# Pacing of the row-gather batches on the Pool queue: how each batch waits for the one before it

A Trainium2 kernel in raw Bass, reviewed for correctness before it was run.

## The reference

~~~python
import numpy as np
import jax
import jax.numpy as jnp
def _softmax(x, axis=-1):
    return jax.nn.softmax(x, axis=axis)
def _gelu(x):
    return jax.nn.gelu(x, approximate=True)
def _silu(x):
    return jax.nn.silu(x)
def _sigmoid(x):
    return jax.nn.sigmoid(x)
def _layernorm(x, axis=-1, eps=1e-05):
    m = jnp.mean(x, axis=axis, keepdims=True)
    v = jnp.var(x, axis=axis, keepdims=True)
    return (x - m) / jnp.sqrt(v + eps)
def _scatter_add(tgt, idx, src, axis=0):
    return tgt.at[idx].add(src)
def _segment_sum(src, seg, n):
    return jax.ops.segment_sum(src, seg, n)
kernel_name = 'mk_gnn_preln_d4_gnn_r8_c6eebd'
def setup_inputs(seed: int=0):
    np.random.seed(seed)
    _w = jnp.asarray
    def _rec_inputs():
        import jax
        import jax.numpy as jnp
        _gk = jax.random.key(seed)
        x = -0.000202 + 1 * jax.random.normal(jax.random.fold_in(_gk, 1), (12500, 64), jnp.float32)
        src = jax.random.randint(jax.random.fold_in(_gk, 2), (200000,), 0, 12500, jnp.int32)
        dst = jnp.minimum((12500 * jax.random.uniform(jax.random.fold_in(_gk, 3), (200000,)) ** 2.0).astype(jnp.int32), 99999)
        _o = jnp.argsort(dst, stable=True)
        src = src[_o]
        dst = dst[_o]
        edge_type_4 = jax.random.randint(jax.random.fold_in(_gk, 13), (200000,), 0, 4, jnp.int32)
        edge_weight = jax.random.uniform(jax.random.fold_in(_gk, 14), (200000,), jnp.float32, 0.0, 0.999999)
        return (x, src, dst, edge_type_4, edge_weight)
    x, src, dst, edge_type_4, edge_weight = _rec_inputs()
    def _L0_gnn_setup():
        import jax, jax.numpy as jnp
        import numpy as np
        N_NODES = 12500
        N_EDGES = 200000
        DIM = 64
        key = jax.random.key(seed)
        ks = jax.random.split(key, 5)
        x = jax.random.normal(ks[0], (N_NODES, DIM), dtype=jnp.float32)
        edge_index = jax.random.randint(ks[1], (2, N_EDGES), 0, N_NODES, dtype=jnp.int64)
        scale = 1.0 / np.sqrt(DIM)
        W1 = jax.random.normal(ks[2], (DIM, DIM), dtype=jnp.float32) * scale
        b1 = jnp.zeros((DIM,), dtype=jnp.float32)
        W2 = jax.random.normal(ks[3], (DIM, DIM), dtype=jnp.float32) * scale
        b2 = jnp.zeros((DIM,), dtype=jnp.float32)
        return {'x': x, 'edge_index': edge_index, 'W1': W1, 'b1': b1, 'W2': W2, 'b2': b2}
    _L0_gnn_all = _L0_gnn_setup()
    _L0_gnn_in = {k: v for k, v in _L0_gnn_all.items() if k in ('W1', 'b1', 'W2', 'b2')}
    del _L0_gnn_all
    def _L1_gnn_setup():
        import jax, jax.numpy as jnp
        import numpy as np
        N = 6250
        E = 100000
        H = 64
        K = 4
        STEPS = 4
        def _gru_cell(a, feat, w_ih, w_hh, b_ih, b_hh):
            gi = a @ w_ih.T + b_ih
            gh = feat @ w_hh.T + b_hh
            i_r, i_z, i_n = jnp.split(gi, 3, axis=-1)
            h_r, h_z, h_n = jnp.split(gh, 3, axis=-1)
            r = jax.nn.sigmoid(i_r + h_r)
            z = jax.nn.sigmoid(i_z + h_z)
            n = jnp.tanh(i_n + r * h_n)
            return (1.0 - z) * n + z * feat
        key = jax.random.key(seed)
        ks = jax.random.split(key, 10)
        s = 0.05
        return {'h': jax.random.normal(ks[0], (N, H), jnp.float32), 'W': jax.random.normal(ks[1], (K, H, H), jnp.float32) * s, 'b': jax.random.normal(ks[2], (K, H), jnp.float32) * s, 'w_ih': jax.random.normal(ks[3], (3 * H, H), jnp.float32) * s, 'w_hh': jax.random.normal(ks[4], (3 * H, H), jnp.float32) * s, 'b_ih': jax.random.normal(ks[5], (3 * H,), jnp.float32) * s, 'b_hh': jax.random.normal(ks[6], (3 * H,), jnp.float32) * s, 'src': jax.random.randint(ks[7], (E,), 0, N, dtype=jnp.int32), 'dst': jax.random.randint(ks[8], (E,), 0, N, dtype=jnp.int32), 'etypes': jax.random.randint(ks[9], (E,), 0, K, dtype=jnp.int32)}
    _L1_gnn_all = _L1_gnn_setup()
    _L1_gnn_in = {k: v for k, v in _L1_gnn_all.items() if k in ('W', 'b', 'w_ih', 'w_hh', 'b_ih', 'b_hh')}
    del _L1_gnn_all
    def _L2_gnn_setup():
        import jax, jax.numpy as jnp
        import numpy as np
        N_NODES = 12500
        N_EDGES = 156250
        DIM = 64
        def _gcn_norm(edge_index, num_nodes):
            loop = jnp.arange(num_nodes, dtype=edge_index.dtype)
            row = jnp.concatenate([edge_index[0], loop])
            col = jnp.concatenate([edge_index[1], loop])
            w = jnp.ones(row.shape[0], dtype=jnp.float32)
            deg = jax.ops.segment_sum(w, col, num_segments=num_nodes)
            dinv = jnp.where(deg > 0, jax.lax.rsqrt(deg), 0.0)
            norm = dinv[row] * dinv[col]
            return (row, col, norm)
        def _gcn_conv(h, row, col, norm, W, b, num_nodes):
            h = h @ W
            msg = h[row] * norm[:, None]
            out = jax.ops.segment_sum(msg, col, num_segments=num_nodes)
            return out + b
        key = jax.random.key(seed)
        ks = jax.random.split(key, 7)
        x = jax.random.normal(ks[0], (N_NODES, DIM), dtype=jnp.float32)
        edge_index = jax.random.randint(ks[1], (2, N_EDGES), 0, N_NODES, dtype=jnp.int64)
        edge_weight = jax.random.uniform(ks[2], (N_EDGES,), dtype=jnp.float32)
        s = 1.0 / np.sqrt(DIM)
        W1 = jax.random.uniform(ks[3], (DIM, DIM), dtype=jnp.float32, minval=-s, maxval=s)
        b1 = jnp.zeros((DIM,), dtype=jnp.float32)
        W2 = jax.random.uniform(ks[4], (DIM, DIM), dtype=jnp.float32, minval=-s, maxval=s)
        b2 = jnp.zeros((DIM,), dtype=jnp.float32)
        return {'x': x, 'edge_index': edge_index, 'edge_weight': edge_weight, 'W1': W1, 'b1': b1, 'W2': W2, 'b2': b2}
    _L2_gnn_all = _L2_gnn_setup()
    _L2_gnn_in = {k: v for k, v in _L2_gnn_all.items() if k in ('W1', 'b1', 'W2', 'b2')}
    del _L2_gnn_all
    def _L3_gnn_setup():
        import jax, jax.numpy as jnp
        import numpy as np
        NEG_SLOPE = 0.3
        BN_EPS = 1e-05
        key = jax.random.key(seed)
        k1, k2, k3, k4 = jax.random.split(key, 4)
        N, E, IN_DIM, OUT_DIM = (6250, 100000, 64, 64)
        feature = jax.random.normal(k1, (N, IN_DIM), dtype=jnp.float32)
        edge_index = jax.random.randint(k2, (2, E), 0, N, dtype=jnp.int64)
        lim = 1.0 / np.sqrt(2 * IN_DIM)
        W = jax.random.uniform(k3, (OUT_DIM, 2 * IN_DIM), minval=-lim, maxval=lim, dtype=jnp.float32)
        b = jax.random.uniform(k4, (OUT_DIM,), minval=-lim, maxval=lim, dtype=jnp.float32)
        gamma = jnp.ones((OUT_DIM,), dtype=jnp.float32)
        beta = jnp.zeros((OUT_DIM,), dtype=jnp.float32)
        return {'feature': feature, 'edge_index': edge_index, 'W': W, 'b': b, 'gamma': gamma, 'beta': beta}
    _L3_gnn_all = _L3_gnn_setup()
    _L3_gnn_in = {k: v for k, v in _L3_gnn_all.items() if k in ('W', 'b', 'gamma', 'beta')}
    del _L3_gnn_all
    return {'x': x, 'src': src, 'dst': dst, 'edge_type_4': edge_type_4, 'edge_weight': edge_weight, 'L0_gnn_W1': _L0_gnn_in['W1'], 'L0_gnn_b1': _L0_gnn_in['b1'], 'L0_gnn_W2': _L0_gnn_in['W2'], 'L0_gnn_b2': _L0_gnn_in['b2'], 'L1_gnn_W': _L1_gnn_in['W'], 'L1_gnn_b': _L1_gnn_in['b'], 'L1_gnn_w_ih': _L1_gnn_in['w_ih'], 'L1_gnn_w_hh': _L1_gnn_in['w_hh'], 'L1_gnn_b_ih': _L1_gnn_in['b_ih'], 'L1_gnn_b_hh': _L1_gnn_in['b_hh'], 'L2_gnn_W1': _L2_gnn_in['W1'], 'L2_gnn_b1': _L2_gnn_in['b1'], 'L2_gnn_W2': _L2_gnn_in['W2'], 'L2_gnn_b2': _L2_gnn_in['b2'], 'L3_gnn_W': _L3_gnn_in['W'], 'L3_gnn_b': _L3_gnn_in['b'], 'L3_gnn_gamma': _L3_gnn_in['gamma'], 'L3_gnn_beta': _L3_gnn_in['beta']}
def reference(x, src, dst, edge_type_4, edge_weight, L0_gnn_W1, L0_gnn_b1, L0_gnn_W2, L0_gnn_b2, L1_gnn_W, L1_gnn_b, L1_gnn_w_ih, L1_gnn_w_hh, L1_gnn_b_ih, L1_gnn_b_hh, L2_gnn_W1, L2_gnn_b1, L2_gnn_W2, L2_gnn_b2, L3_gnn_W, L3_gnn_b, L3_gnn_gamma, L3_gnn_beta):
    import jax
    import jax.numpy as jnp
    def _L0_gnn_ref(x, edge_index, W1, b1, W2, b2):
        import jax, jax.numpy as jnp
        import numpy as np
        N_NODES = 12500
        N_EDGES = 200000
        DIM = 64
        src, dst = (edge_index[0], edge_index[1])
        msg = jax.nn.relu(x[src])
        agg = jax.ops.segment_sum(msg, dst, num_segments=x.shape[0])
        h = (1.0 + 0.0) * x + agg
        h = jax.nn.relu(h @ W1 + b1) @ W2 + b2
        return jax.nn.relu(h)
    def _L1_gnn_ref(h, W, b, w_ih, w_hh, b_ih, b_hh, src, dst, etypes):
        import jax, jax.numpy as jnp
        import numpy as np
        N = 6250
        E = 100000
        H = 64
        K = 4
        STEPS = 4
        def _gru_cell(a, feat, w_ih, w_hh, b_ih, b_hh):
            gi = a @ w_ih.T + b_ih
            gh = feat @ w_hh.T + b_hh
            i_r, i_z, i_n = jnp.split(gi, 3, axis=-1)
            h_r, h_z, h_n = jnp.split(gh, 3, axis=-1)
            r = jax.nn.sigmoid(i_r + h_r)
            z = jax.nn.sigmoid(i_z + h_z)
            n = jnp.tanh(i_n + r * h_n)
            return (1.0 - z) * n + z * feat
        num_nodes = h.shape[0]
        def step(feat, _):
            transformed = jnp.einsum('nd,khd->knh', feat, W) + b[:, None, :]
            msgs = transformed[etypes, src]
            a = jax.ops.segment_sum(msgs, dst, num_segments=num_nodes)
            feat = _gru_cell(a, feat, w_ih, w_hh, b_ih, b_hh)
            return (feat, None)
        feat, _ = jax.lax.scan(step, h, None, length=STEPS)
        return feat
    def _L2_gnn_ref(x, edge_index, edge_weight, W1, b1, W2, b2):
        import jax, jax.numpy as jnp
        import numpy as np
        N_NODES = 12500
        N_EDGES = 156250
        DIM = 64
        def _gcn_norm(edge_index, num_nodes):
            loop = jnp.arange(num_nodes, dtype=edge_index.dtype)
            row = jnp.concatenate([edge_index[0], loop])
            col = jnp.concatenate([edge_index[1], loop])
            w = jnp.ones(row.shape[0], dtype=jnp.float32)
            deg = jax.ops.segment_sum(w, col, num_segments=num_nodes)
            dinv = jnp.where(deg > 0, jax.lax.rsqrt(deg), 0.0)
            norm = dinv[row] * dinv[col]
            return (row, col, norm)
        def _gcn_conv(h, row, col, norm, W, b, num_nodes):
            h = h @ W
            msg = h[row] * norm[:, None]
            out = jax.ops.segment_sum(msg, col, num_segments=num_nodes)
            return out + b
        n = x.shape[0]
        row, col, norm = _gcn_norm(edge_index, n)
        h = _gcn_conv(x, row, col, norm, W1, b1, n)
        h = jax.nn.relu(h)
        out = _gcn_conv(h, row, col, norm, W2, b2, n)
        return out
    def _L3_gnn_ref(feature, edge_index, W, b, gamma, beta):
        import jax, jax.numpy as jnp
        import numpy as np
        NEG_SLOPE = 0.3
        BN_EPS = 1e-05
        N = feature.shape[0]
        src, dst = (edge_index[0], edge_index[1])
        x_i = feature[dst]
        x_j = feature[src]
        msg_in = jnp.concatenate([x_i, x_j - x_i], axis=-1)
        h = msg_in @ W.T + b
        mean = jnp.mean(h, axis=0)
        var = jnp.var(h, axis=0)
        h = (h - mean) * jax.lax.rsqrt(var + BN_EPS) * gamma + beta
        h = jnp.where(h >= 0, h, NEG_SLOPE * h)
        summed = jax.ops.segment_sum(h, dst, num_segments=N)
        counts = jax.ops.segment_sum(jnp.ones((h.shape[0],), h.dtype), dst, num_segments=N)
        return summed / jnp.maximum(counts, 1.0)[:, None]
    edge_index = jnp.stack([src, dst])
    h = jnp.maximum(_layernorm(x, axis=-1), 0.0)
    x = x + _L0_gnn_ref(h, edge_index, L0_gnn_W1, L0_gnn_b1, L0_gnn_W2, L0_gnn_b2)
    h = jnp.maximum(_layernorm(x, axis=-1), 0.0)
    x = x + _L1_gnn_ref(h, L1_gnn_W, L1_gnn_b, L1_gnn_w_ih, L1_gnn_w_hh, L1_gnn_b_ih, L1_gnn_b_hh, src, dst, edge_type_4)
    h = jnp.maximum(_layernorm(x, axis=-1), 0.0)
    x = x + _L2_gnn_ref(h, edge_index, edge_weight, L2_gnn_W1, L2_gnn_b1, L2_gnn_W2, L2_gnn_b2)
    h = jnp.maximum(_layernorm(x, axis=-1), 0.0)
    x = x + _L3_gnn_ref(h, edge_index, L3_gnn_W, L3_gnn_b, L3_gnn_gamma, L3_gnn_beta)
    return x
_drawn_inputs = setup_inputs
def setup_inputs(seed=0):
    import zlib
    import numpy as np
    out = dict(_drawn_inputs(seed))
    spreads = {'L0_gnn_b1': (0.0, 0.8),
     'L0_gnn_b2': (0.0, 0.8),
     'L2_gnn_b1': (0.0, 0.8),
     'L2_gnn_b2': (0.0, 0.613),
     'L3_gnn_gamma': (1.0, 0.6),
     'L3_gnn_beta': (0.0, 0.8)}
    factors = {'L1_gnn_w_hh': 4.212,
     'L1_gnn_b_ih': 8.0,
     'L1_gnn_b_hh': 8.0,
     'L2_gnn_W1': 2.731,
     'L3_gnn_b': 64.0,
     'L1_gnn_b': 2.875}
    for name, (base, spread) in spreads.items():
        noise = np.random.default_rng([zlib.crc32(name.encode()), seed]).standard_normal(out[name].shape)
        drawn = base * np.exp(spread * noise) if base else spread * noise
        out[name] = jnp.asarray(drawn.astype(out[name].dtype))
    for name, factor in factors.items():
        out[name] = (out[name] * factor).astype(out[name].dtype)
    return out
~~~

## The kernel before

This version passed the check below.

Parts that the change does not touch are left out, as marked.

~~~python
import math
from contextlib import ExitStack
import concourse.bass as bass
from concourse import mybir
F32 = mybir.dt.float32
I32 = mybir.dt.int32
BF16 = mybir.dt.bfloat16
ALU = mybir.AluOpType
ACT = mybir.ActivationFunctionType
AX_X = mybir.AxisListType.X
P = 128
N = 12500
E = 200000
D = 64
TYPES = 4
STEPS = 4
SLOPE = 0.3
EPS = 1e-5
CH = 2
NB = -(-N // P)
NBX = NB + 2 * CH
NCH = NB // CH
ROWS = -(-E // P)
VISITS = ROWS - 1 + NB
VT = -(-VISITS // P)
GRP = 10
HALF = GRP // 2
PITCH = D + 1
BANK = 512
GROUPS = VISITS // GRP
SPAN = GROUPS // 2
SLOTS = SPAN + NCH
RING = 30
RING_ROWS = RING * GRP
BATCHES = -(-ROWS // GRP)
ODD_BATCHES = BATCHES // 2
IN_ROWS = [ROWS - ODD_BATCHES * GRP, ODD_BATCHES * GRP]
REACH = (GRP - 1 + NB - 1) // GRP + 1
BY_GRP = (6554, 16)
BY_SPAN = (3277, 16)
BY_RING = (874, 18)
GIN, GATED, MIXED, CONV, LAST, EDGE = 0, (1, 2, 3), 4, 5, 6, 7
WRITES_SUMS = {GIN: 0, 1: 0, 2: 0, 3: 0, MIXED: 4, CONV: 1}
SUMS_AT = [1]
for _n in range(EDGE):
    SUMS_AT.append(SUMS_AT[-1] + GROUPS + (SLOTS if _n in WRITES_SUMS else 0))
STAT_CH = 14
STAT = -(-GROUPS // STAT_CH) * STAT_CH
QUADS = -(-GRP // 4)
LPG = 4 * QUADS
CHUNK_AT, FREE_AT, LAST_AT, APART_AT = 256, 512, 768, 800
LOADS = 21
S_MEAN, S_VAR, S_ROOT, S_SCALE, S_MIDST, S_TMP, S_SIGN = range(7)
HOLD = 4
TINY = 1e-20
PIECES = [(0, 42), (42, 74), (74, 92), (92, 98)]
FAR = 1 << 20
assert (GROUPS - 6) % HOLD == 0
assert PIECES[-1][1] == NB == 3 * 6 + 2 * ((GROUPS - 6) // HOLD)
assert GROUPS * GRP == VISITS and 2 * SPAN == GROUPS and SPAN % 2 == 1 and SLOTS % 2 == 0
assert NCH * CH == NB and BATCHES % 2 == 1 and RING % 2 == 0
assert all((k * BY_GRP[0]) >> BY_GRP[1] == k // GRP for k in range(ROWS + NB + 2 * GRP))
assert all((k * BY_SPAN[0]) >> BY_SPAN[1] == k // (2 * GRP) for k in range(VISITS))
assert all((k * BY_RING[0]) >> BY_RING[1] == k // RING_ROWS for k in range(ROWS))
def gnn_kernel(nc, x, dst_rows, src_cols, type_cols, row_ends, batch_ends, L0_W1, L0_b1, L0_W2, L0_b2, L1_Wt, L1_b,
               L1_wih, L1_whh, L1_bih, L1_bhh, L2_W1, L2_b1, L2_W2, L2_b2, L3_Wt, L3_b, L3_gamma, L3_beta, out):
    def dram(name, shape, dt):
        return nc.dram_tensor(name, shape, dt).ap()
# ... lines 69 to 78 left out
    with ExitStack() as ctx:
        def sb(name, shape, dt=F32):
            return ctx.enter_context(nc.sbuf_tensor(name, shape, dt))
        def sem(name):
            return ctx.enter_context(nc.semaphore(name))
# ... lines 84 to 89 left out
        ps = ctx.enter_context(nc.psum_tensor("ps", [P, 8 * BANK], F32))
        RINGF = sb("RINGF", [P, RING_ROWS * PITCH])
        A = sb("A", [P, NBX * P])
        DLOC = sb("DLOC", [P, VT * P])
        IDX = sb("IDX", [P, VT * P], I32)
        IDX4 = sb("IDX4", [P, VT * P], I32)
        LISTS = sb("LISTS", [P, GROUPS * LPG], I32)
        OH = sb("OH", [P, 2, GRP, P])
        TEMP = sb("TEMP", [P, 4736])
        ZERO = sb("ZERO", [1, BANK], BF16)
        CNT = sb("CNT", [P, NBX])
        DINV = sb("DINV", [P, NBX])
        SA = sb("SA", [P, NBX])
        SB = sb("SB", [P, NBX])
        IDENT = sb("IDENT", [P, P])
        IOTAR = sb("IOTAR", [P, P])
        VIS = sb("VIS", [P, VT])
        BND = sb("BND", [P, NB])
        ENDS = sb("ENDS", [P, VT], I32)
        ENDF = sb("ENDF", [P, VT])
        CNTB = sb("CNTB", [P, NB])
        TS = sb("TS", [P, NB])
        IOB = sb("IOB", [P, NB])
        BJ = sb("BJ", [P, VT])
        BJ128 = sb("BJ128", [P, VT])
        TJF = sb("TJF", [P, VT])
        TJ = sb("TJ", [P, VT], I32)
        BT = sb("BT", [VT, P], I32)
        WHEN = sb("WHEN", [P, 2, NCH], I32)
        TWICE = sb("TWICE", [P, NCH])
        TURN = sb("TURN", [P, NCH], I32)
        HITS = sb("HITS", [P, 2, NCH])
        DUE = sb("DUE", [P, 2])
        LASTROW = sb("LASTROW", [P, BATCHES], I32)
        ONES = sb("ONES", [P, P])
        NONE = sb("NONE", [P, CH, D])
        XS = sb("XS", [P, 2, CH, D])
        XIN = sb("XIN", [P, 2, CH, D])
        EPSC = sb("EPSC", [P, 1])
        WG = sb("WG", [P, 4 * D])
        BG = sb("BG", [1, 2, 4 * D])
        BG3 = sb("BG3", [PITCH, CH * 4 * D], BF16)
        ONE16 = sb("ONE16", [PITCH, P], BF16)
        WT = sb("WT", [PITCH, TYPES * D])
# ... lines 134 to 139 left out
        BC = sb("BC", [P, 5, D])
        ST = sb("ST", [P, 7, D])
        Af = A[:, :]
        A3 = Af.rearrange("p (b f) -> p b f", f=P)
        SUMS, FEAT = A3[:, 0:NB, 0:D], A3[:, 0:NB, D:P]
# ... lines 145 to 147 left out
        FIRST, CHUNK, FREE, LASTS, APART = (MORE[:, at:at + n] for at, n in (
            (0, GROUPS), (CHUNK_AT, SLOTS), (FREE_AT, BATCHES), (LAST_AT, 2), (APART_AT, SLOTS // 2)))
        PICK = cut(TEMP, 0, [2, CH, P])
        XG = cut(TEMP, 512, [2, CH * P])
        XT = cut(TEMP[0:PITCH, :], 1024, [2, CH * P])
        R1 = cut(TEMP[0:PITCH, :], 1536, [2, CH * P])
        RZ = cut(TEMP, 2048, [2, CH, P])
        NN = cut(TEMP, 2560, [2, CH, D])
        NEXT = cut(TEMP, 2816, [2, CH, D])
        DZ = cut(TEMP, 3072, [CH, D])
        CEN = cut(TEMP, 3200, [2, CH, D])
        SQ = cut(TEMP, 3456, [CH, D])
        TW = cut(TEMP, 3584, [2, CH * TYPES * D])
        LN = cut(TEMP, 4608, [2, 4, CH])
        OHf = OH[:, :, :, :].rearrange("p a u e -> p (a u e)")
        BELOW = cut(TEMP, 0, [NB, VT])
        EB = OHf[:, 0:VT * P].bitcast(I32).rearrange("p (g e) -> p g e", g=VT)
        DL16 = OHf[:, VT * P:VT * P + VT * P // 2].bitcast(BF16).rearrange("p (g e) -> p g e", g=VT)
        DVIS = cut(TEMP, 0, [VT, P])
        LOW = RINGF[:, NB * D:NB * D + VT * P].bitcast(I32)
        BLK = TEMP[0:1, 0:VT * P].bitcast(I32)
        VROW = TEMP[0:1, VT * P:VT * P + VISITS].bitcast(I32).rearrange("a (g u) -> a g u", u=GRP)
        KTMP = OHf[0:1, 0:VISITS].bitcast(I32).rearrange("a (g u) -> a g u", u=GRP)
        MASK = IDX4[:, :].bitcast(F32)
        AT = SLOT1
        OTS = cut(TEMP, 0, [2, GRP, P])
        DROW = TEMP[:, 2 * GRP * P:3 * GRP * P].bitcast(BF16).rearrange("p (h u e) -> p h u e", h=2, u=GRP)
        TOTALS = cut(TEMP, 3 * GRP * P, [2, P])
        JOINED, SQUARED = (OHf[:, k * 2 * GRP * D:(k + 1) * 2 * GRP * D].rearrange(
            "p (h u f) -> p h u f", h=2, u=GRP) for k in range(2))
        LOADED, ACTED, REST = (cut(RINGF, k * HOLD * GRP * D, [HOLD, GRP, D]) for k in range(3))
        MOVED = cut(RINGF, 14 * GRP * D + NB * D, [2, GRP, D])
        LOW16 = RINGF[:, 12 * GRP * D:14 * GRP * D].bitcast(BF16).rearrange("p (k u f) -> p k u f", k=HOLD, u=GRP)
        X3 = cut(RINGF, 14 * GRP * D, [NB, D])
        HIGH16, MID16 = (t.rearrange("p k u f -> p (k u f)").bitcast(BF16).rearrange(
            "p (k u f w) -> p k u f w", k=HOLD, u=GRP, w=2)[:, :, :, :, 1] for t in (ACTED, REST))
        SHORT = TEMP[:, 1536:1536 + GRP * P].bitcast(BF16).rearrange("p (h u e) -> p h u e", h=2, u=GRP)
        OH16 = OHf.bitcast(BF16).rearrange("p (k u e) -> p k u e", k=HOLD, u=GRP)
        def bank(k):
            return ps[:, k * BANK:(k + 1) * BANK]
        places = ps[:, 0:4 * BANK].rearrange("p (h a c) -> p h a c", h=2, a=2)
        ps_g = places[:, :, :, 0:HALF * PITCH].rearrange("p h a (u f) -> p h a u f", u=HALF)
        ps_u = places[:, :, :, 0:HALF * D].rearrange("p h a (u f) -> p h a u f", u=HALF)
        ps_ramp = [bank(2 * h)[:, BANK - P:BANK] for h in range(2)]
        ps_t, ps_t2 = bank(4)[:, 0:CH * P], bank(4)[:, CH * P:]
        ps_gate = [bank(5 + k).rearrange("p (c f) -> p c f", c=CH) for k in range(2)]
        ps_hid = [bank(5 + k)[0:D, 0:CH * P] for k in range(2)]
        ps_x = [bank(5 + k)[:, CH * P:CH * P + CH * D].rearrange("p (c f) -> p c f", c=CH) for k in range(2)]
        ps_b = [bank(5 + k)[:, 0:D] for k in range(2)]
        ps_type = bank(7).rearrange("p (c f) -> p c f", c=CH)
        ps_conv = bank(7)[:, 0:CH * D].rearrange("p (c f) -> p c f", c=CH)
        ps_vu = bank(7)[:, 0:CH * P].rearrange("p (c f) -> p c f", c=CH)
        ps_stat = [bank(4 + w)[:, 0:2 * STAT] for w in range(2)]
        ps_lane = bank(7)[:, 0:1]
        ps_mid = bank(6)[:, 0:D]
        ends_in, x_in, w_in, typ_in, more_in = sems("ends_in", "x_in", "w_in", "typ_in", "more_in")
        iota_done, vnum_set, dve_done, below, totals, rows_known, rows_in = sems(
            "iota_done", "vnum_set", "dve_done", "below", "totals", "rows_known", "rows_in")
        cols_done, turned, tabled, blk_out, blk_in, loc_set, dloc_cast, dloc_out, due_set, due_turned = sems(
            "cols_done", "turned", "tabled", "blk_out", "blk_in", "loc_set", "dloc_cast", "dloc_out", "due_set",
            "due_turned")
        centred, squared, varred, rooted, normed, idx_set, table_out = sems(
            "centred", "squared", "varred", "rooted", "normed", "idx_set", "table_out")
        pool_go = sem("pool_go")
        weights_set, root_deg, more_clear, at_in = sems("weights_set", "root_deg", "more_clear", "at_in")
        rows_gated = sems("rows_gated0", "rows_gated1")
        rows_other = sems("rows_other0", "rows_other1")
        onehot = sems("onehot0", "onehot1")
        batch_in, ring_free, product, sums, table_ready = sems(
            "batch_in", "ring_free", "product", "sums", "table_ready")
        s_picked, s_turned, s_copied, s_gated = sems("s_picked", "s_turned", "s_copied", "s_gated")
        s_relu, s_hidden, s_sig, s_pre, s_tanh, s_mix = sems(
            "s_relu", "s_hidden", "s_sig", "s_pre", "s_tanh", "s_mix")
        s_xs, s_sum, s_cen, s_sq, s_root, s_rstd, s_feat = sems(
            "s_xs", "s_sum", "s_cen", "s_sq", "s_root", "s_rstd", "s_feat")
        s_turned2, s_copied2, s_made, s_typed, s_conv = sems(
            "s_turned2", "s_copied2", "s_made", "s_typed", "s_conv")
        sent = sems("sent0", "sent1")
        x_come, x_out = sems("x_come0", "x_come1"), sems("x_out0", "x_out1")
        x3_in, x_held = sems("x3_in", "x_held")
        kept_out, short_out, drow_in = (sems(f"{n}0", f"{n}1") for n in ("kept_out", "short_out", "drow_in"))
        kept_in, short_in = (sems(*(f"{n}{k}" for k in range(HOLD))) for n in ("kept_in", "short_in"))
        short_set = sem("short_set")
        stat_wide, stat_sum, stat_var, stat_root, mask_set = sems(
            "stat_wide", "stat_sum", "stat_var", "stat_root", "mask_set")
        e_turned, e_picked, e_joined, e_squared, e_counted = (
            sem(f"e_{n}") for n in ("turned", "picked", "joined", "squared", "counted"))
        e_moved, e_acted, e_rest, e_low, e_product, e_added = (
            sem(f"e_{n}") for n in ("moved", "acted", "rest", "low", "product", "added"))
        e_zeroed, e_weighed = sems("e_zeroed", "e_weighed")
        result, stored = sems("result", "stored")
        block = ctx.enter_context(nc.Block())
        def rows_of(n):
            return (rows_gated, n - 1) if 1 <= n <= STEPS else (rows_other, max(0, n - STEPS))
        def positions(eng, span, *stages):
            for p in range(SLOTS + max(lag for lag, _ in stages)):
                if p < SPAN:
                    span(p)
                for lag, stage in stages:
                    if 0 <= p - lag < SLOTS:
                        stage(p - lag, (p - lag) % 2, (p - lag) // 2, p >= SPAN)
        def groups_in_fours(body):
            def of(eng):
                for g in range(GROUPS):
                    body(g, g % 2, g % HOLD, g // 2, g // HOLD)
            return of
        def later(v, least=1):
            return not isinstance(v, int) or v >= least
        def group_cols(t, g):
            return t[:, bass.ds(g * GRP, GRP)]
        def chunk_of(t, c):
            return t[:, bass.ds(c, CH), :]
        def by_block(table, width):
            return table.rearrange("(p b t) f -> p b (t f)", p=P, b=NBX, t=width // D)
        @block.sync
        def _(sp):
            sp.dma_start(ENDS[:, :], row_ends).then_inc(ends_in, 16)
            sp.dma_start(X0, x[:, 0:NB, :]).then_inc(x_in, 16)
            sp.dma_start(IDX[:, :], src_cols).then_inc(typ_in, 16)
            sp.dma_start(IDX4[:, :], type_cols).then_inc(typ_in, 16)
            loads = [(W01[:, :], L0_W1), (B01[:, :], L0_b1.rearrange("(p a) -> p a", a=1)),
                     (W02[0:D, :], L0_W2), (W02[D:D + 1, :], L0_b2.rearrange("(a n) -> a n", a=1)),
                     (WT[0:D, :], L1_Wt), (WT[D:D + 1, :], L1_b),
                     (WG[0:D, 0:3 * D], L1_wih), (WG[D:P, 0:2 * D], L1_whh[:, 0:2 * D]),
                     (WG[D:P, 3 * D:4 * D], L1_whh[:, 2 * D:3 * D]),
                     (BG[:, 0, 0:3 * D], L1_bih), (BG[:, 1, 0:2 * D], L1_bhh[:, 0:2 * D]),
                     (BG[:, 1, 3 * D:4 * D], L1_bhh[:, 2 * D:3 * D]),
                     (W2[:, 0, :], L2_W1), (W2[:, 1, :], L2_W2),
                     (W3A[:, :], L3_Wt[0:D, :]), (W3[:, 0, :], L3_Wt[D:P, :])]
            loads += [(BC[:, k, :], r.partition_broadcast(P)) for k, r in
                      enumerate((L2_b1, L2_b2, L3_b, L3_gamma, L3_beta))]
            assert len(loads) == LOADS
            for o, i in loads:
                sp.dma_start(o, i).then_inc(w_in, 16)
            sp.wait_ge(more_clear, 1)
            sp.dma_start(FREE, batch_ends).then_inc(more_in, 16)
            sp.wait_ge(normed, 1)
            sp.dma_start(by_block(tab_gin, D), A3[:, :, 0:D]).then_inc(table_out, 16)
            sp.wait_ge(dloc_cast, 1)
            sp.dma_start(dloc_dram.rearrange("(g p) e -> p g e", p=P), DL16).then_inc(dloc_out, 16)
            sp.wait_ge(tabled, 2)
            sp.dma_start(blk_dram, BT[:, :]).then_inc(blk_out, 16)
            sp.wait_ge(blk_out, 16)
            sp.dma_start(BLK, blk_dram.rearrange("g (a e) -> a (g e)", a=1)).then_inc(blk_in, 16)
            sp.wait_ge(loc_set, 1)
            for n in range(EDGE):
                rows, turn = rows_of(n)
                def come(h, count):
                    sp.wait_ge(rows[h], turn * (16 * IN_ROWS[h]) + count * 16)
                    sp.sem_inc(batch_in, 1)
                def free(b):
                    groups = sp.value_load(FREE[:, bass.ds(b - RING, 1)], min_val=1, max_val=GROUPS)
                    sp.wait_ge(product, n * GROUPS + groups)
                    sp.sem_inc(ring_free, 1)
                for i in range(0, RING // 2 - 1):
                    for h in range(2):
                        come(h, i * GRP + GRP)
                for i in range(RING // 2 - 1, ODD_BATCHES - 1):
                    for h in range(2):
                        come(h, i * GRP + GRP)
                        free(2 * i + h + 2)
                come(0, ODD_BATCHES * GRP)
                free(BATCHES - 1)
                come(1, IN_ROWS[1])
                come(0, IN_ROWS[0])
                for h in range(2):
                    count = sp.value_load(LASTS[:, h:h + 1], min_val=16, max_val=8 * SLOTS)
                    sp.wait_ge(sent[h], n * (8 * SLOTS) + count)
                    sp.sem_inc(table_ready, 1)
                if n == GIN:
                    sp.dma_start(AT.rearrange("a (g u) -> a g u", u=LPG)[:, :, 0:GRP],
                                 blk_dram.rearrange("g (a e) -> a (g e)", a=1)[:, 0:VISITS].rearrange(
                                     "a (g u) -> a g u", u=GRP)).then_inc(at_in, 16)
            def load_row(g, h):
                sp.dma_start(DROW[:, h, :, :].rearrange("p u e -> p (u e)"),
                             dloc_dram[bass.ds(g * GRP, GRP), :].rearrange("u e -> (u e)").partition_broadcast(P)
                             ).then_inc(drow_in[h], 16)
            def keep(g, h):
                sp.wait_ge(e_joined, g + 1)
                sp.dma_start(kept[:, bass.ds(g * GRP, GRP), :], JOINED[:, h, :, :]).then_inc(kept_out[h], 16)
            def load_and_keep(g, h):
                sp.wait_ge(e_turned, g - 1)
                load_row(g, h)
                keep(g - 2, h)
            for h in range(2):
                sp.wait_ge(sent[h], EDGE * (8 * SLOTS))
            for h in range(2):
                load_row(h, h)
            for i in range(1, SPAN):
                for h in range(2):
                    load_and_keep(2 * i + h, h)
            for h in range(2):
                keep(GROUPS - 2 + h, h)
            def load_back(g, k):
                sp.dma_start(LOADED[:, k, :, :], kept[:, bass.ds(g * GRP, GRP), :]).then_inc(kept_in[k], 16)
            def load_group(g, h, k, i, q):
                if later(g, HOLD):
                    sp.wait_ge(e_moved, g - HOLD + 1)
                    load_back(g, k)
            for g in range(HOLD):
                sp.wait_ge(kept_out[g % 2], (g // 2 + 1) * 16)
                load_back(g, g)
            for h in range(2):
                sp.wait_ge(kept_out[h], SPAN * 16)
            for h in range(2):
                sp.wait_ge(x_out[h], SLOTS * 16)
            sp.dma_start(X3, x_last[:, 0:NB, :]).then_inc(x3_in, 16)
            groups_in_fours(load_group)(sp)
            for k, (first, last) in enumerate(PIECES):
                sp.wait_ge(result, k + 1)
                sp.dma_start(out[:, first:last, :], X3[:, first:last, :]).then_inc(stored, 16)
            sp.wait_ge(stored, 16 * len(PIECES))
        @block.gpsimd
        def _(pool):
            kw = dict(allow_small_or_imprecise_dtypes=True)
            nc.gpsimd.iota(IOTAR[:, :], [[1, P]], base=0, channel_multiplier=0, **kw).then_inc(iota_done, 1)
            nc.gpsimd.iota(VIS[:, :], [[P, VT]], base=0, channel_multiplier=1, **kw).then_inc(iota_done, 1)
            nc.gpsimd.iota(BND[:, :], [[P, NB]], base=P, channel_multiplier=0, **kw).then_inc(iota_done, 1)
            nc.gpsimd.iota(IOB[:, :], [[1, NB]], base=1, channel_multiplier=0, **kw).then_inc(iota_done, 1)
            nc.gpsimd.iota(VROW, [[GRP, GROUPS], [1, GRP]], base=0, channel_multiplier=0).then_inc(vnum_set, 1)
            nc.gpsimd.iota(TWICE[:, :], [[CH, NCH]], base=-CH * NCH, channel_multiplier=0, **kw).then_inc(vnum_set, 1)
            nc.gpsimd.iota(TURN[:, :], [[1, NCH]], base=0, channel_multiplier=0).then_inc(vnum_set, 1)
            nc.gpsimd.iota(LASTROW[:, :], [[GRP, BATCHES]], base=GRP - 1, channel_multiplier=0).then_inc(vnum_set, 1)
            pool.wait_ge(rows_known, 1)
            for g in range(VT):
                nc.gpsimd.indirect_dma_start(
                    out=EB[:, g, :], out_offset=None, in_=dst_rows,
                    in_offset=bass.IndirectOffsetOnAxis(ap=TJ[:, g:g + 1], axis=0)).then_inc(rows_in, 16)
            def gather(n, table, index, pitch):
                rows, turn = rows_of(n)
                def landed(b, but=0):
                    pool.wait_ge(rows[b % 2], turn * (16 * IN_ROWS[b % 2]) + (b // 2 + 1) * (16 * GRP) - 16 * but)
                for b in range(BATCHES):
                    h = b % 2
                    if b >= 2 and b % 2 == 0:
                        landed(b - 1)
                        pool.sem_inc(pool_go, 1)
                    if b >= RING and n < EDGE:
                        pool.wait_ge(ring_free, n * (BATCHES - RING) + b - RING + 1)
                        pool.sem_inc(pool_go, 1)
                    elif b >= RING:
                        pool.wait_ge(e_joined, min(b - RING + REACH, GROUPS))
                        pool.sem_inc(pool_go, 1)
                    for k in range(b * GRP, min((b + 1) * GRP, ROWS)):
                        at = (k % RING_ROWS) * pitch
                        if n == EDGE and b >= 1 and k % GRP == 2:
                            landed(b - 1)
                            pool.sem_inc(batch_in, 1)
                        nc.gpsimd.indirect_dma_start(
                            out=RINGF[:, at:at + D], out_offset=None, in_=table,
                            in_offset=bass.IndirectOffsetOnAxis(ap=index[:, k:k + 1], axis=0)
                        ).then_inc(rows[h], 16)
                if n == EDGE:
                    pool.wait_ge(rows[0], (turn + 1) * (16 * IN_ROWS[0]))
                    pool.sem_inc(batch_in, 1)
            pool.wait_ge(idx_set, 1)
            pool.wait_ge(table_out, 16)
            gather(GIN, tab_gin, IDX, PITCH)
            for n in (*GATED, MIXED):
                pool.wait_ge(table_ready, 2 * n)
                gather(n, tab_gated[n % 2], IDX4, D)
            pool.wait_ge(table_ready, 2 * CONV)
            gather(CONV, tab_gcn[0], IDX, D)
            pool.wait_ge(table_ready, 2 * LAST)
            gather(LAST, tab_gcn[1], IDX, D)
            pool.wait_ge(table_ready, 2 * EDGE)
            gather(EDGE, tab_edge, IDX, D)
            def low(g, k):
                pool.wait_ge(e_rest, g + 1)
                nc.gpsimd.tensor_tensor(LOW16[:, k, :, :], REST[:, k, :, :], MID16[:, k, :, :], ALU.subtract
                                        ).then_inc(e_low, 1)
            def split(g, h, k, i, q):
                pool.wait_ge(e_acted, g + 1)
                nc.gpsimd.tensor_tensor(REST[:, k, :, :], ACTED[:, k, :, :], HIGH16[:, k, :, :], ALU.subtract
                                        ).then_inc(e_rest, 1)
                if later(g):
                    low(g - 1, (k + 3) % HOLD)
            groups_in_fours(split)(pool)
            low(GROUPS - 1, (GROUPS - 1) % HOLD)
        @block.scalar
        def _(act):
            act.wait_ge(centred, 1)
            nc.scalar.activation(SUMS, H[:, :, :], ACT.Square).then_inc(squared, 1)
            nc.scalar.copy(FEAT, X0).then_inc(x_held, 1)
            act.wait_ge(varred, 1)
            nc.scalar.activation(SB[:, 0:NB], SA[:, 0:NB], ACT.Sqrt, bias=EPSC[:, 0:1], scale=1.0 / D
                                 ).then_inc(rooted, 1)
            act.wait_ge(cols_done, 1)
            nc.scalar.copy(DL16, DVIS).then_inc(dloc_cast, 1)
            act.wait_ge(turned, 1)
            nc.scalar.copy(DLOC[:, :], ps[:, 0:VT * P]).then_inc(tabled, 1)
            act.wait_ge(turned, 2)
            nc.scalar.copy(BT[:, :], bank(4)[0:VT, 0:P]).then_inc(tabled, 1)
            act.wait_ge(loc_set, 1)
            def no_groups(p):
                pass
            def copied(n, rows):
                def stage(s, odd, i, tail):
                    act.wait_ge(s_turned, n * SLOTS + s + 1)
                    if later(s, 2) or n:
                        act.wait_ge(s_gated, n * SLOTS + s - 1)
                    nc.scalar.copy(XG[0:rows, odd, :], ps_t[0:rows, :]).then_inc(s_copied, 1)
                return stage
            def copied2(n, func):
                def stage(s, odd, i, tail):
                    act.wait_ge(s_turned2, n * SLOTS + s + 1)
                    if later(s, 2) or n:
                        act.wait_ge(s_made, n * SLOTS + s - 1)
                    nc.scalar.activation(XT[0:D, odd, :], ps_t2[0:D, :], func).then_inc(s_copied2, 1)
                return stage
            def hidden(s, odd, i, tail):
                act.wait_ge(s_gated, s + 1)
                if later(s, 2):
                    act.wait_ge(s_hidden, s - 1)
                nc.scalar.activation(R1[0:D, odd, :], ps_hid[odd], ACT.Relu, bias=B01[:, 0:1]).then_inc(s_relu, 1)
            def spread(turn):
                def stage(s, odd, i, tail):
                    act.wait_ge(s_cen, turn * SLOTS + s + 1)
                    for k in range(CH):
                        nc.scalar.activation(SQ[:, k, :], CEN[:, odd, k, :], ACT.Square, scale=0.125,
                                             accum_out=LN[:, odd, 1, k:k + 1]).then_inc(s_sq, 1)
                return stage
            def root(turn):
                def stage(s, odd, i, tail):
                    act.wait_ge(s_sq, (turn * SLOTS + s + 1) * CH)
                    nc.scalar.activation(LN[:, odd, 2, :], LN[:, odd, 1, :], ACT.Sqrt, bias=EPSC[:, 0:1]).then_inc(s_root, 1)
                return stage
            def gates(n):
                def stage(s, odd, i, tail):
                    act.wait_ge(s_gated, n * SLOTS + s + 1)
                    nc.scalar.activation(RZ[:, odd, :, :], ps_gate[odd][:, :, 0:2 * D], ACT.Sigmoid).then_inc(s_sig, 1)
                return stage
            def bent(n):
                def stage(s, odd, i, tail):
                    act.wait_ge(s_pre, ((n - 1) * SLOTS + s) * 2 + 2)
                    nc.scalar.activation(ps_gate[odd][:, :, 0:D], NN[:, odd, :, :], ACT.Tanh).then_inc(s_tanh, 1)
                return stage
            def fetch(s, odd, i, tail):
                c = act.value_load(CHUNK[:, bass.ds(s, 1)], min_val=0, max_val=NB + CH)
                if later(s, 2):
                    act.wait_ge(s_xs, SLOTS + s - 1)
                nc.scalar.dma_start(XIN[:, odd, :, :], chunk_of(x_gin, c)).then_inc(x_come[odd], 16)
            def store(table, turn):
                def stage(s, odd, i, tail):
                    c = act.value_load(CHUNK[:, bass.ds(s, 1)], min_val=0, max_val=NB + CH)
                    act.wait_ge(s_xs, turn * SLOTS + s + 1)
                    nc.scalar.dma_start(chunk_of(table, c), XS[:, odd, :, :]).then_inc(x_out[odd], 16)
                return stage
            def send(n, table, width, done, turn):
                def stage(s, odd, i, tail):
                    c = act.value_load(CHUNK[:, bass.ds(s, 1)], min_val=0, max_val=NB + CH)
                    act.wait_ge(done, turn * SLOTS + s + 1)
                    nc.scalar.dma_start(chunk_of(by_block(table, width), c),
                                        TW[:, odd, 0:CH * width].rearrange("p (c f) -> p c f", c=CH)
                                        ).then_inc(sent[odd], 16)
                return stage
            def typed(n):
                def stage(s, odd, i, tail):
                    act.wait_ge(s_made, n * SLOTS + s + 1)
                    if later(s, 2) or n:
                        act.wait_ge(sent[odd], n * (8 * SLOTS) + i * 16)
                    nc.scalar.copy(TW[:, odd, :], bank(7)).then_inc(s_typed, 1)
                return stage
            positions(act, no_groups, (1, hidden), (0, copied(GIN, D)), (4, typed(GIN)),
                      (4, send(GIN, tab_gated[1], TYPES * D, s_typed, GIN)), (3, copied2(GIN, ACT.Copy)), (2, spread(0)),
                      (2, root(0)), (2, store(x_gin, 0)))
            act.wait_ge(sums, SUMS_AT[1])
            nc.scalar.activation(SB[:, :], CNT[:, :], ACT.Sqrt, bias=ONES[:, 0:1]).then_inc(root_deg, 1)
            for n in GATED:
                positions(act, no_groups, (1, gates(n)), (0, copied(n, P)), (1, bent(n)), (3, typed(n)),
                          (3, send(n, tab_gated[(n + 1) % 2], TYPES * D, s_typed, n)), (2, copied2(n, ACT.Copy)))
            for h in range(2):
                act.wait_ge(x_out[h], SLOTS // 2 * 16)
            positions(act, no_groups, (1, gates(MIXED)), (0, copied(MIXED, P)), (2, spread(1)),
                      (1, bent(MIXED)), (2, root(1)), (3, copied2(MIXED, ACT.Copy)), (0, fetch),
                      (4, send(MIXED, tab_gcn[0], D, s_conv, 0)))
            def shorten(p):
                for h in range(2):
                    g = 2 * p + h
                    act.wait_ge(onehot[h], CONV * SPAN + p + 1)
                    if later(p, 1):
                        act.wait_ge(short_out[h], p * 16)
                    nc.scalar.activation(SHORT[:, h, :, :], OH[:, h, :, :], ACT.Copy).then_inc(short_set, 1)
                    act.wait_ge(short_set, g + 1)
                    nc.scalar.dma_start(shorts[:, bass.ds(g * GRP, GRP), :], SHORT[:, h, :, :]
                                        ).then_inc(short_out[h], 16)
            positions(act, shorten, (0, copied2(CONV, ACT.Relu)), (1, send(CONV, tab_gcn[1], D, s_conv, 1)))
            positions(act, no_groups, (1, copied2(LAST, ACT.Copy)), (0, spread(2)), (0, root(2)), (0, store(x_last, 2)),
                      (2, send(LAST, tab_edge, D, s_conv, 2)))
            def square(g, h):
                act.wait_ge(e_joined, g + 1)
                nc.scalar.activation(SQUARED[:, h, :, :], JOINED[:, h, :, :], ACT.Square).then_inc(e_squared, 1)
            for h in range(2):
                square(h, h)
            for i in range(1, SPAN):
                for h in range(2):
                    square(2 * i + h, h)
            def load_short(g, k):
                nc.scalar.dma_start(OH16[:, k, :, :], shorts[:, bass.ds(g * GRP, GRP), :]).then_inc(short_in[k], 16)
            act.wait_ge(e_counted, GROUPS)
            for h in range(2):
                act.wait_ge(kept_out[h], SPAN * 16)
            for g in range(HOLD):
                load_short(g, g)
            act.wait_ge(stat_var, 1)
            nc.scalar.activation(ST[:, S_ROOT, :], ST[:, S_VAR, :], ACT.Sqrt, bias=EPSC[:, 0:1]).then_inc(stat_root, 1)
            act.wait_ge(e_moved, 1)
            def weigh(b):
                nc.scalar.activation(A3[:, bass.ds(b, 1), D:P], ST[:, S_SCALE:S_SCALE + 1, :], ACT.Copy,
                                     scale=CNT[:, bass.ds(b, 1)]).then_inc(e_weighed, 1)
            def zero_places(g, h, k, i, q):
                if later(g, 2):
                    act.wait_ge(e_added, g)
                nc.scalar.activation(places[:, h, :, 0:HALF * PITCH], NONE[:, :, 0:1].broadcast_to([P, 2, HALF * PITCH]),
                                     ACT.Copy).then_inc(e_zeroed, 1)
                if later(g, 2) and (not isinstance(g, int) or g < GROUPS - 2):
                    load_short(g + 2, (k + 2) % HOLD)
                if isinstance(g, int) and g < 6:
                    for b in range(3 * g, 3 * g + 3):
                        weigh(b)
                elif h == 0:
                    weigh(i + 15)
            groups_in_fours(zero_places)(act)
        @block.tensor
        def _(pe):
            pe.wait_ge(below, 1)
            nc.tensor.matmul(ps[:, 0:NB], ONES[:, :], CNTB[:, :], start=True, stop=True).then_inc(totals, 1)
            pe.wait_ge(due_set, 1)
            for k in range(2):
                ins = nc.tensor.matmul(bank(5)[0:1, k * P:(k + 1) * P], DUE[:, k:k + 1], IDENT[:, :], start=True,
                                       stop=True)
            ins.then_inc(due_turned, 1)
            pe.wait_ge(cols_done, 1)
            for g in range(VT):
                ins = nc.tensor.transpose(ps[:, g * P:(g + 1) * P], DVIS[:, g, :], IDENT[:, :])
            ins.then_inc(turned, 1)
# ... lines 584 to 650 left out
            def gates(n):
                def stage(s, odd, i, tail):
                    pe.wait_ge(s_copied, n * SLOTS + s + 1)
                    if n == MIXED and later(s, 2):
                        pe.wait_ge(s_xs, SLOTS + s - 1)
                    else:
# ... lines 657 to 738 left out
        def _(dve):
# ... lines 740 to 744 left out
            V = nc.vector
# ... lines 746 to 1151 left out
def kernel(**inputs):
# ... lines 1153 to 1179 left out
    args = {k: nc.dram_tensor(k, v.shape, mybir.dt.from_np(v.dtype), kind="ExternalInput").ap()
            for k, v in arrays.items()}
    out = nc.dram_tensor("out", (P, NB, D), F32, kind="ExternalOutput").ap()
# ... lines 1183 to 1186 left out
~~~

## The change

The Pool engine gathers edge rows into a 30-batch SBUF ring, ten indirect DMAs per batch, with even and odd batches counted on two semaphores. The change replaces a full drain before every even batch with a lighter wait before every batch. Batch `b` may start once all but one of the DMAs of batch `b - 1` have been counted. The tail of one batch then overlaps the head of the next, and the number of gathers in flight stays bounded.

~~~diff
--- before.py
+++ after.py
@@ -378,10 +378,10 @@
                 def landed(b, but=0):
                     pool.wait_ge(rows[b % 2], turn * (16 * IN_ROWS[b % 2]) + (b // 2 + 1) * (16 * GRP) - 16 * but)
                 for b in range(BATCHES):
                     h = b % 2
-                    if b >= 2 and b % 2 == 0:
-                        landed(b - 1)
+                    if b >= 1:
+                        landed(b - 1, but=1)
                         pool.sem_inc(pool_go, 1)
                     if b >= RING and n < EDGE:
                         pool.wait_ge(ring_free, n * (BATCHES - RING) + b - RING + 1)
                         pool.sem_inc(pool_go, 1)
~~~

## The check

The check is the build for the chip, then a run in the instruction-level simulator with its race detector on. The run must end, and the outputs must be finite and agree with the reference within bounds. The ways it can end:

A. it passes
B. a data race: two accesses to the same memory (SBUF, PSUM or DRAM) that nothing orders, a PSUM bank conflict among them
C. a semaphore race: a wait that different increments can meet, or an increment or clear that is not ordered with a wait and can change what the wait sees
D. deadlock or hang: instructions wait on each other for ever, whether the build finds the cycle, the simulator stops, or the run times out
E. NaN or inf turns up in an output or on the way
F. wrong values: finite, but they differ from the reference by more than the check allows
G. a read of memory that was never written or still holds another tile's data, or an access out of bounds
H. the build refuses the kernel: no space, an operand or instruction that the hardware rules do not allow, or a check of the builder such as low-precision accumulation
I. the chip stops the program with an error

## The review, before the run

**Sizes.** `ROWS` = 1563 and `BATCHES` = 157: 156 batches of ten DMAs and a last one of three. Each DMA adds 16, so a full batch adds 160 to `rows[b % 2]`. `IN_ROWS` = [783, 780]. Four turns reach at most 4·783·16 = 50112.

**Hang.** `landed(b - 1, but=1)` asks for 144 of the 160 that batch `b - 1` brings. Those DMAs are already issued and depend on nothing later. The last call is `landed(155, but=1)`, on a full batch. No wait lacks increments.

**Ring reuse.** `pool.wait_ge(ring_free, ...)` and, for `EDGE`, `e_joined` are unchanged and still guard overwriting of `RINGF`. Layer starts after `GIN` are still held by `table_ready`. Indices, pitches and numerics do not change.

**`pool_go`.** It now gets 156 increments from this branch per layer instead of 78. No shown line waits on it; it only separates consecutive waits.

**Who reads `rows`.** For layers before `EDGE`, sync runs `come(h, i * GRP + GRP)`, which waits for exact batch totals and then raises `batch_in`. That count licenses reads of the ring. A total such as `rows[0] >= 160` is sound only if batch 2, which uses the same semaphore, cannot post before batch 0 has fully landed.

- For `b >= RING`, sync closes this itself. `free(b)` follows the `come` of batch `b - 2`, so batch `b` is issued only after that wait is over.
- For `b < RING`, sync sends nothing back to Pool. Only the edited wait orders batch `b` against batch `b - 2`.

**Old form.** Before batch 2, `landed(1)` waited for all 160 on `rows[1]`. The Trainium skill's "DMA: Bandwidth & Descriptors" says a SWDGE transfer gets +1 from each of 16 engines, each increment landing after that engine's earlier writes. A full count on batch 1 therefore proves that every engine is also past batch 0.

**New form.** Ten DMAs are in flight and the wait is for 144 of 160. Nothing fixes which increments make up the 144. Fifteen engines finishing all ten DMAs give 150 while the sixteenth has posted none.

- Batch 1 then starts, and its own 144 can be met the same way. Batch 2 starts and adds to `rows[0]`.
- The fifteen engines need only ten more increments to lift 150 to 160. `come(0, 10)` passes with batch 0 incomplete, and `batch_in` admits readers to ring rows that have not landed.

The same page warns about this: two in-flight DMAs on one semaphore can fill each other's counts. Elsewhere the shown code waits for full counts on a semaphore with nothing later in flight: `sent[odd]`, `short_out[h]`.

**`EDGE`.** The full `landed(b - 1)` at `k % GRP == 2` remains, and the last batch does contain k = 1562. Batch `b + 1` is thus ordered after `b - 1` there. The partial wait at the head of each batch is still ambiguous in itself.

**What could save it.** If the simulator treats each gather as one +16 and completes the Pool queue strictly in order, 144 means exactly the first nine. Then 144 on `rows[1]` implies that batch 0 landed, and everything is ordered. The old code needs some queue order too, since in the layers before `EDGE` Pool never waits on batch 0 directly. However, whole-DMA order would have made the old drain unnecessary for these semaphore totals, which suggests the weaker per-engine order.

**Least trusted place:** `landed(b - 1, but=1)`, first at `b = 1` of `GIN`, and the `rows[0]` wait for 160 that it no longer protects. A detector would probably name the semaphore before any `RINGF` access. In a plain run the data would probably arrive in time, so wrong values are unlikely to show first.

Chances: A 0.25, B 0.07, C 0.62, D 0.02, E 0.01, F 0.01, G 0.01, H 0.01, I 0.00.

Forecast: C

## The result

The version failed with a semaphore race.

~~~text
SemaphoreRace: Pool (I-14861) waits for semaphore $136 rows_other0 >= 144, which can be met by Pool (I-14832) (incremented it to 16), Pool (I-14835) (incremented it to 32), Pool (I-14838) (incremented it to 48), Pool (I-14841) (incremented it to 64), Pool (I-14844) (incremented it to 80), Pool (I-14847) (incremented it to 96), Pool (I-14850) (incremented it to 112), Pool (I-14853) (incremented it to 128), Pool (I-14856) (incremented it to 144) and also by Pool (I-14835) (incremented it to 32), Pool (I-14838) (incremented it to 48), Pool (I-14841) (incremented it to 64), Pool (I-14844) (incremented it to 80), Pool (I-14847) (incremented it to 96), Pool (I-14850) (incremented it to 112), Pool (I-14853) (incremented it to 128), Pool (I-14856) (incremented it to 144), Pool (I-14859) (incremented it to 160): on hardware the wait may pass after either.
~~~

## The repair

A later version passed the same check. Against the failing version:

~~~diff
--- before.py
+++ after.py
@@ -369,36 +369,31 @@
             nc.gpsimd.iota(TURN[:, :], [[1, NCH]], base=0, channel_multiplier=0).then_inc(vnum_set, 1)
             nc.gpsimd.iota(LASTROW[:, :], [[GRP, BATCHES]], base=GRP - 1, channel_multiplier=0).then_inc(vnum_set, 1)
             pool.wait_ge(rows_known, 1)
             for g in range(VT):
                 nc.gpsimd.indirect_dma_start(
                     out=EB[:, g, :], out_offset=None, in_=dst_rows,
                     in_offset=bass.IndirectOffsetOnAxis(ap=TJ[:, g:g + 1], axis=0)).then_inc(rows_in, 16)
             def gather(n, table, index, pitch):
                 rows, turn = rows_of(n)
-                def landed(b, but=0):
-                    pool.wait_ge(rows[b % 2], turn * (16 * IN_ROWS[b % 2]) + (b // 2 + 1) * (16 * GRP) - 16 * but)
                 for b in range(BATCHES):
                     h = b % 2
-                    if b >= 1:
-                        landed(b - 1, but=1)
-                        pool.sem_inc(pool_go, 1)
                     if b >= RING and n < EDGE:
                         pool.wait_ge(ring_free, n * (BATCHES - RING) + b - RING + 1)
                         pool.sem_inc(pool_go, 1)
                     elif b >= RING:
                         pool.wait_ge(e_joined, min(b - RING + REACH, GROUPS))
                         pool.sem_inc(pool_go, 1)
                     for k in range(b * GRP, min((b + 1) * GRP, ROWS)):
                         at = (k % RING_ROWS) * pitch
-                        if n == EDGE and b >= 1 and k % GRP == 2:
-                            landed(b - 1)
-                            pool.sem_inc(batch_in, 1)
+                        if b >= 1 and k % GRP == 1:
+                            pool.wait_ge(rows[1 - h], turn * (16 * IN_ROWS[1 - h]) + ((b + 1) // 2) * (16 * GRP))
+                            pool.sem_inc(batch_in if n == EDGE else pool_go, 1)
                         nc.gpsimd.indirect_dma_start(
                             out=RINGF[:, at:at + D], out_offset=None, in_=table,
                             in_offset=bass.IndirectOffsetOnAxis(ap=index[:, k:k + 1], axis=0)
                         ).then_inc(rows[h], 16)
                 if n == EDGE:
                     pool.wait_ge(rows[0], (turn + 1) * (16 * IN_ROWS[0]))
                     pool.sem_inc(batch_in, 1)
             pool.wait_ge(idx_set, 1)
             pool.wait_ge(table_out, 16)
~~~

## Which parts matter

Each of these was run through the same check:

- only the part of the repair at lines 393 to 395 (from `if n == EDGE and b >= 1 and k % GRP == 2:`) of the failing version: failed with a semaphore race, as before

## Why

**The fault.** The change added these lines to `gather`:

`if b >= 1:` / `landed(b - 1, but=1)`

`landed` asks for `turn * (16 * IN_ROWS[b % 2]) + (b // 2 + 1) * (16 * GRP) - 16 * but`. In layer `GIN`, `rows_of(0)` gives `rows_other` with turn 0. At `b = 1` the wait is therefore `rows_other0 >= 0 + 160 - 16 = 144`, which is the wait in the message. No other layer uses `rows_other` with turn 0, and no other batch gives 144 on `rows_other0`.

Batch 0 issues ten gathers, each with `.then_inc(rows[h], 16)`, and all ten may be in flight at the wait. The message lists those ten increments, 16 to 160, as I-14832 to I-14859 in steps of three. It then names two sets of nine that reach 144: the first to ninth, and the second to tenth. The wait does not say which gather is still missing, and the checker refuses it for that. This holds with each gather counted as a whole +16, so no split over DMA engines is needed.

**What the partial wait also weakened.** Sync counts finished batches with `sp.wait_ge(rows[h], turn * (16 * IN_ROWS[h]) + count * 16)` and then raises `batch_in`. Before the change, batch 2 was issued only after a full count on batch 1. After it, in the layers before `EDGE`, batches 0 and 2 share `rows[0]` with only partial waits between them. Batch 2's increments could then help fill the 160 meant for batch 0. The check stopped earlier, so this second consequence was not reported.

**The repair.** It does two things.

- It removes `landed` and the `but=1` wait.
- Before the second gather of every batch after the first it waits for the full count of the previous one, on top of the turn's base: `rows[1 - h]` at `((b + 1) // 2) * (16 * GRP)`. At `b = 1` that is 160. Only one set of increments can make it, because batch 2, the next user of that semaphore, is issued later in Pool's program order.

Each batch still overlaps the previous tail by one gather. When batch `b + 1` first increments its semaphore, batch `b - 1` on the same one has fully landed. The last batch holds k = 1560 to 1562, so its wait at k = 1561 does occur. This cures the ambiguity and does not merely hide it: every `rows` wait on Pool is again a full batch total, with one batch outstanding on that semaphore.

**What the run of a part decides.** Putting in only the replacement of the `EDGE` block (lines 393 to 395), which adds the full wait to all layers, still failed with a semaphore race. The partial wait remained in that version. Adding a sound wait after it was not enough.

Removal without the new full wait was not run. Layers before `EDGE` would then have no Pool wait between batches 0 and 2, so the `come` totals would be open to mixing. The choice between `batch_in` and `pool_go` preserves the old `EDGE` signalling. Moving that signal from `k % GRP == 2` to `== 1` is not itself shown to matter.

**Not settled.** The version before passed although, in the layers before `EDGE`, Pool covered batch 0 only through batch 1's full count. The exact order the checker grants between gathers of one queue is therefore not shown. Restoring the old `if b >= 2 and b % 2 == 0: landed(b - 1)` is the smallest known way back, since that version passed.

## On a chip

The refused wait itself admits no reader of the ring, but the code then lets sync's batch total be filled by a later batch, so ring rows could be read before they land. This rests on the code and on the Trainium skill's page "DMA: Bandwidth & Descriptors", which reports stale reads when DMAs in flight share a semaphore. It would take one DMA engine lagging the others by about ten gathers, and no chip run is shown.

## The review in hindsight

The forecast was right, as was the place: "`landed(b - 1, but=1)`, first at `b = 1` of `GIN`". The deciding step was "Nothing fixes which increments make up the 144", which is what the tool prints.

The review then took a longer road than needed. Its main case ran through sixteen engines and sync's 160 being filled by batch 2, while the tool objected one step earlier, to Pool's own wait. The remark that the partial wait is "still ambiguous in itself" appears only under `EDGE`, although it applies equally to `GIN`.

The way out that it left open, "treats each gather as one +16 and completes the Pool queue strictly in order", is the only ground it gave for the 0.25 for passing. The message does use whole +16 steps but allows nine of the ten without the first.

The page that the review cites speaks against that escape: it says that nothing orders DMAs across the 16 engines.

## What to carry to other kernels

When a wait on a DMA semaphore is loosened below the full count of what is in flight, ask which increments can make up the number; if two sets can, the wait does not prove any transfer that one of them leaves out, and the race detector refused such a wait here. To overlap batches, keep full counts and move the wait later in the issue order, as the repair does by placing it after the first gather of the next batch; check that nothing issued before the wait, beyond the batch it counts, raises the same semaphore (here the next batch counts on the other one). Adding a sound wait after an ambiguous one does not excuse it, as the run of the part shows.
